# A change to a kernel

A Trainium2 kernel in raw Bass. Each change is traced through the code before it is run; then its result is given, and at the end why.

## The inputs

From the reference program:

~~~python
kernel_name = 'mk_seq_postln_d2_jaxref_r8_7576e4'
~~~

The reference program's inputs, by name, type and shape:

~~~text
L0_attn_x: float32 [2, 1024, 128]
L0_attn_W_K: float32 [16, 64, 128]
L0_attn_W_Q: float32 [16, 64, 128]
L0_attn_W_V: float32 [16, 64, 128]
L0_attn_W_O: float32 [128, 1024]
L0_ffn_W_r: float32 [128, 128]
L0_ffn_W_k: float32 [128, 128]
L0_ffn_W_v: float32 [128, 128]
L0_ffn_mu_r: float32 [128]
L0_ffn_mu_k: float32 [128]
L1_attn_bv_q: float32 [16, 8]
L1_attn_bv_k: float32 [16, 8]
L1_attn_bv_v: float32 [16, 8]
L1_ffn_Wr: float32 [128, 8]
L1_ffn_br: float32 [8]
L1_ffn_W1: float32 [8, 128, 128]
L1_ffn_b1: float32 [8, 128]
L1_ffn_W2: float32 [8, 128, 128]
L1_ffn_b2: float32 [8, 128]
~~~

## The kernel

This version passes the check below. Parts that the changes do not touch are left out, as marked.

~~~python
# ... lines 1 to 4 stand in the diff
ACT = mybir.ActivationFunctionType
AX = mybir.AxisListType
F32 = mybir.dt.float32
F32R = mybir.dt.float32r
BF16 = mybir.dt.bfloat16
P = 128
B = 2
T = 1024
NB = T // P
HALF = 512
PAIRS = 8
DH0 = 64
STEPS = B * PAIRS
# ... lines 18 to 28 left out
    at, users, free = {}, {}, 0
    before = {}
# ... lines 31 to 33 left out
        wide = 2 if isinstance(fill[1], tuple) and fill[1][0] >= 4 else 1
        at[fill] = [(free + n) % SLOTS for n in range(wide)]
        before[fill] = [(users[slot], n) for n, slot in enumerate(at[fill]) if slot in users]
# ... lines 37 to 47 left out
def softmax_attention(nc, psum, x_t, w_kq, w_v, tril, z_t, wo, w_o, w_o_loaded):
    with ExitStack() as ctx:
        def sb(name, shape, dt=F32):
            return ctx.enter_context(nc.sbuf_tensor("a0_" + name, shape, dt))
        def sem(name):
            return ctx.enter_context(nc.semaphore("a0_" + name))
# ... lines 54 to 63 left out
        V_SET = NB * 2 * P
# ... lines 65 to 88 left out
        exp_ready = sem("exp_ready")
# ... lines 90 to 152 left out
            def weigh(s, i):
                pe.wait_ge(v_scaled_ready, place(s, i) + 1)
                if PLACE[i] == 0 and s > 0:
                    pe.wait_ge(z_copied, s)
                w = (i + 1) * P
                for c0, c1 in ((0, min(w, HALF)), (HALF, w)):
                    if c1 <= c0:
                        continue
                    for h in range(2):
                        m = pe.matmul(z_acc[h * DH0:(h + 1) * DH0, c0:c1], v_scaled[i][:, h, :],
                                      e[h][i][:, c0:c1], start=(PLACE[i] == 0),
                                      stop=True, skip_group_check=True)
                m.then_inc(z_steps, 1)
# ... lines 166 to 223 left out
            def exponentials(s, i):
                for h in range(2):
                    act.wait_ge(min_ready, number(s, i, h) + 1)
                    nc.scalar.activation(e[h][i][:, :], e[h][i][:, :], ACT.Exp,
                                         bias=row_min[:, h, i:i + 1], scale=-1.0,
                                         accum_out=row_sum[:, h, i:i + 1]).then_inc(exp_ready, 1)
# ... lines 230 to 340 left out
GB = HALF // P
GROUPS = B * NB // GB
# ... lines 343 to 359 left out
def norm_root(nc, pool, norm, g, minus_half):
    shifted, square, inverse = norm["shifted"][g % 2], norm["square"][g % 2], norm["inverse"][g % 2]
    done, before = norm["root_steps"], g * ROOT_STEPS
    pool.wait_ge(norm["variance_ready"], (g + 1) * GB)
    nc.gpsimd.tensor_scalar(shifted[:, :], norm["moments"][g % 2][:, :, 1], EPS, None, ALU.add).then_inc(done, 1)
    pool.wait_ge(done, before + 1)
    nc.gpsimd.tensor_tensor(inverse[:, :], shifted[:, :], minus_half, ALU.pow).then_inc(done, 1)
    pool.wait_ge(done, before + 2)
    nc.gpsimd.tensor_tensor(square[:, :], inverse[:, :], inverse[:, :], ALU.mult).then_inc(done, 1)
    pool.wait_ge(done, before + 3)
    nc.gpsimd.tensor_tensor(square[:, :], square[:, :], shifted[:, :], ALU.mult).then_inc(done, 1)
    pool.wait_ge(done, before + 4)
    nc.gpsimd.tensor_scalar(square[:, :], square[:, :], -0.5, 1.5, ALU.mult, ALU.add).then_inc(done, 1)
    pool.wait_ge(done, before + 5)
    nc.gpsimd.tensor_tensor(inverse[:, :], inverse[:, :], square[:, :], ALU.mult).then_inc(norm["inverse_ready"], 1)
# ... lines 375 to 383 left out
QUAD = 4
QUADS = B * H1 // QUAD
PARTS = 4
# ... lines 387 to 393 left out
HIGH_HALF_FIRST = 2
RING1 = 6
BEHIND = 2
CHUNKS = [("q", 0), ("k", 0), ("q", 1), ("k", 1)]
STACK_AHEAD_AT = {5: ("q", 0), 6: ("k", 0), 8: ("q", 1)}
# ... lines 399 to 405 stand in the diff
        def sem(name):
            return ctx.enter_context(nc.semaphore("m_" + name))
        bank_a = [psum[:, g * HALF:(g + 1) * HALF] for g in range(GROUPS)]
# ... lines 409 to 411 left out
        def blocks(x):
            return x.rearrange("p (j d) -> p j d", j=GB)
        x2 = sb("x2", [P, B * NB, P])
        work = sb("work", [P, 8 * T])
# ... lines 416 to 420 left out
        mixed = [[in_work() for _ in range(2)] for _ in ("r", "k")]
        gate = [in_work() for _ in range(2)]
        y1 = [blocks(in_work()) for _ in range(2)]
# ... lines 424 to 429 stand in the diff
        w3 = sb("w3", [P, 3, P])
        cols = sb("cols", [P, 8])
# ... lines 432 to 434 left out
        xt_hi, xt_lo = sb("xt_hi", [P, B * T], F32R), sb("xt_lo", [P, B * T], F32R)
        q_stack = [sb(f"q{n}", [P, T], F32R) for n in range(2)]
        k_stack = [sb(f"k{n}", [P, T], F32R) for n in range(2)]
# ... lines 438 to 443 stand in the diff
        out_ready = sem("out_ready")
        x1_ready = sem("x1_ready")
# ... lines 446 to 473 left out
        attn_ready = sem("attn_ready")
# ... lines 475 to 480 stand in the diff
        ident, from_key_on = experts["consts"][:, P:2 * P], experts["consts"][:, 2 * P:3 * P]
        EXPERT_LOADS = len(experts["loads"])
        MU_R, MU_K, SQ, SK, OMR, OMK, SS = range(7)
        block = ctx.enter_context(nc.Block())
        def rows(g):
            return slice(g * GB, (g + 1) * GB)
# ... lines 487 to 498 left out
        def chunk_number(s, chunk):
            return s * len(CHUNKS) + CHUNKS.index(chunk)
        def chunk_bank(s, chunk):
            n = CHUNKS.index(chunk)
# ... lines 503 to 509 stand in the diff
                    eng.wait_ge(y3_ready, s)
            elif engine is nc.gpsimd:
# ... lines 512 to 520 stand in the diff
            engine.tensor_tensor(y3_part, out_rows, x2_part, ALU.add).then_inc(y3_ready, 1)
        @block.sync
        def _(sp):
            sp.dma_start(x1[:, :, :], x_rows).then_inc(x_loaded, 16)
            sp.dma_start(cols[:, 0:4], columns).then_inc(small_loaded, 16)
            sp.dma_start(choice[:, :, :, :, :], choices).then_inc(small_loaded, 16)
            sp.dma_start(sv[:, :], sign_v.partition_broadcast(P)).then_inc(small_loaded, 16)
            sp.dma_start(experts["consts"][:, :], experts["consts_dram"]).then_inc(small_loaded, 16)
            sp.dma_start(w3[:, :, :], w_rkv).then_inc(small_loaded, 16)
# ... lines 530 to 535 left out
        def _(pool):
# ... lines 537 to 551 left out
            norm_root(nc, pool, norm2, 3, minus_half)
            pool.wait_ge(last_part["setup_done"], 1)
            for s in range(QUADS - 1):
# ... lines 555 to 562 stand in the diff
            def project(g, half):
# ... lines 564 to 632 left out
            def scores(s, t):
# ... lines 634 to 641 left out
                for i, q0, width in CUTS[t]:
                    for j in range(QUAD):
                        r = slice(j * ROWS, (j + 1) * ROWS)
                        m = pe.matmul(slot_of(s, t, j // 2)[:, j % 2, col:col + width], k_stack[s % 2][r, i * P:(i + 1) * P],
                                      q_stack[s % 2][r, q0:q0 + width], start=True, stop=True)
# ... lines 647 to 653 stand in the diff
                    pe.wait_ge(stack_ready, (s + 1) * len(CHUNKS))
                if t == HIGH_HALF_FIRST:
                    pe.wait_ge(acc_read[1], s)
                n = tile_number(s, t)
                pe.wait_ge(attn_ready, 2 * n + 2)
                if t in DIAGONALS:
                    pe.wait_ge(masked_ready, masks_done(s, t))
                col = 0
                for i, q0, width in CUTS[t]:
                    for j in range(QUAD):
                        m = pe.matmul(acc[32 * j:32 * j + 32, q0:q0 + width], values[s % 2][:, i, j, :],
                                      a[n % RING1][:, j, col:col + width], start=((i, q0, width) in FIRST_TOUCH), stop=True, skip_group_check=True)
                    col += width
                m.then_inc(steps_done, 1)
            pe.wait_ge(choose_ready, 2)
            pe.wait_ge(split_ready, GROUPS)
            for chunk in CHUNKS:
                stack(0, chunk)
            for s in range(QUADS):
                for t in range(NT):
                    scores(s, t)
                    n = tile_number(s, t) - BEHIND
                    if n >= 0:
                        weigh(n // NT, n % NT)
                    if t in STACK_AHEAD_AT and s < QUADS - 1:
# ... lines 679 to 684 stand in the diff
        @block.scalar
        def _(act):
            def transposed1(g):
                act.wait_ge(x1t_psum, g + 1)
                b, t0 = g // 2, g % 2 * HALF
                nc.scalar.activation(x1t[:, b, 1 + t0:1 + t0 + HALF], bank_b[g], ACT.Copy).then_inc(x1t_ready, 1)
# ... lines 691 to 721 left out
            def attention(s, t, pair):
# ... lines 723 to 726 left out
                nc.scalar.activation(a[n % RING1][:, 2 * pair:2 * pair + 2, 0:width_of(t)], slot_of(s, t, pair), ACT.Sigmoid,
# ... lines 728 to 733 stand in the diff
        @block.vector
        def _(dve):
            def sign(out, x, tmp, n):
# ... lines 737 to 739 left out
                nc.vector.tensor_tensor(out, out, tmp, ALU.subtract).then_inc(signs_ready, 1)
# ... lines 741 to 827 left out
            def stacked(s, chunk):
                dve.wait_ge(stack_psum, chunk_number(s, chunk) + 1)
                what, half = chunk
                to = (q_stack if what == "q" else k_stack)[s % 2][:, half * HALF:half * HALF + HALF]
                nc.vector.tensor_copy(to, chunk_bank(s, chunk)).then_inc(stack_ready, 1)
            def turn(s, half):
                dve.wait_ge(steps_done, tile_number(s, NT - 1 if half else LOW_HALF_DONE) + 1)
                if half == 0 and s > 1:
                    dve.wait_ge(rows_ready, (s - 1) * MOVES)
                cut = slice(half * HALF, (half + 1) * HALF)
                nc.vector.transpose(squares[s % 2][:, cut], acc[:, cut]).then_inc(acc_read[half], 1)
            def statistics3(g):
                dve.wait_ge(y3_ready, (g // (GROUPS // B) + 1) * (QUADS // B))
# ... lines 841 to 849 stand in the diff
                dve.wait_ge(w1_high, 1)
                nc.vector.tensor_tensor(experts["w1_lo"][:, :], experts["w1"][:, :],
                                        experts["w1_hi"][:, :].bitcast(F32), ALU.subtract)
            dve.wait_ge(values_zeroed, 2)
            for chunk in CHUNKS:
# ... lines 855 to 887 stand in the diff
def expert_buffers(nc, ctx, z_t, consts, w_router, b_router, w1, b1, w2, b2):
    def sb(name, shape, dt=F32):
        return ctx.enter_context(nc.sbuf_tensor("e_" + name, shape, dt))
    x = {"consts": sb("consts", [P, 3 * P + E1]), "consts_dram": consts,
# ... lines 892 to 894 left out
         "w1_hi": sb("w1_hi", [P, E1 * P], F32R), "w1_lo": sb("w1_lo", [P, E1 * P], F32R)}
    x["loads"] = [(x["w_router"][:, 0:E1], w_router), (x["b_router"][:, :], b_router.partition_broadcast(P)),
# ... lines 897 to 903 stand in the diff
    def sem(name):
        return ctx.enter_context(nc.semaphore("e_" + name))
    bank = [psum[:, n * HALF:(n + 1) * HALF] for n in range(8)]
    hidden_bank = bank[0], bank[7]
# ... lines 908 to 916 stand in the diff
        return slice(g * GB, (g + 1) * GB)
    def two(name, shape, dt=F32):
        return [sb(f"{name}{n}", shape, dt) for n in range(2)]
    consts_f = experts["consts"]
    ident = consts_f[:, P:2 * P]
    wr, br, b1s, b2s, w2s = (experts[name] for name in ("w_router", "b_router", "b1", "b2", "w2"))
    w1_hi, w1_lo = experts["w1_hi"], experts["w1_lo"]
    upto = sb("upto", [P, P], BF16)
    ones = sb("ones", [P, P], BF16)
    free = iter(range(0, RING1 * 2 * T, HALF))
    def in_z_t(width=HALF):
        starts = [next(free) for _ in range(width // HALF)]
# ... lines 929 to 937 stand in the diff
    tied = two("tied", [P, GB, E1])
    top = two("top", [P, GB])
    gate = two("gate", [P, GB])
    chosen = [sb(f"chosen{g}", [P, GB, E1], BF16) for g in range(GROUPS)]
    earlier = two("earlier", [P, E1], BF16)
    group_sum = sb("group_sum", [P, E1])
    placed = two("placed", [P, GB, E1])
    weight = [sb(f"weight{n}", [P, PAD]) for n in range(GROUPS)]
    weight_t = two("weightt", [PAD, P])
# ... lines 947 to 949 left out
    setup_done = sem("setup_done")
    x3t_psum = sem("x3t_psum")
    x3t_ready = sem("x3t_ready")
    logits_t_psum = sem("logits_t_psum")
    logits_t_ready = sem("logits_t_ready")
    logits_psum = sem("logits_psum")
    routed = [sem(f"routed{g}") for g in range(GROUPS)]
    shifted_ready = sem("shifted_ready")
    exp_ready = sem("exp_ready")
    chosen_ready = sem("chosen_ready")
    group_summed = sem("group_summed")
    earlier_ready = sem("earlier_ready")
    places_psum = sem("places_psum")
    gx_ready = sem("gx_ready")
    gxt_psum = sem("gxt_psum")
    gxt_high = sem("gxt_high")
    gxt_ready = sem("gxt_ready")
    weight_ready = sem("weight_ready")
    weight_psum = sem("weight_psum")
    weight_t_ready = sem("weight_t_ready")
    bias_psum = sem("bias_psum")
    y_ready = sem("y_ready")
# ... lines 972 to 984 left out
    def gpsimd_program(pool):
# ... lines 986 to 988 left out
        nc.gpsimd.tensor_copy(upto[:, :], consts_f[:, 2 * P:3 * P]).then_inc(setup_done, 1)
    def gpsimd_roots(pool):
        for g in range(2, GROUPS):
# ... lines 992 to 1040 stand in the diff
                pe.wait_ge(gxt_high, g + 1)
            if step >= 2:
                pe.wait_ge(hid_ready, step - 1)
            at, w = hidden_bank[step % 2], slice(x * P, (x + 1) * P)
            pe.matmul(at, w1_hi[:, w], gxt_hi[g % 2][:, :], start=True, stop=False)
            pe.matmul(at, w1_lo[:, w], gxt_hi[g % 2][:, :], start=False, stop=False)
            if x == 0:
                pe.wait_ge(gxt_ready, g + 1)
            pe.matmul(at, w1_hi[:, w], gxt_lo[g % 2][:, :], start=False, stop=True).then_inc(hid_psum, 1)
        def output(step):
            pe.wait_ge(hid_ready, step + 1)
            if step >= 2:
                pe.wait_ge(expert_read, step - 1)
            for j in range(GB):
# ... lines 1055 to 1125 stand in the diff
            if step >= 2:
# ... lines 1127 to 1212 stand in the diff
        def combine(step):
            g, x = step // E1, step % E1
            if x == 0:
                dve.wait_ge(y_ready, g + 1)
                dve.wait_ge(weight_ready, g + 1)
# ... lines 1218 to 1225 left out
        def statistics4(g):
            dve.wait_ge(expert_read, (g + 1) * E1)
            if g >= 2:
                dve.wait_ge(final_ready, g - 1)
# ... lines 1230 to 1274 stand in the diff
        z_t = ctx.enter_context(nc.sbuf_tensor("z_t", [P, STEPS * T], F32))
        wo = ctx.enter_context(nc.sbuf_tensor("wo", [P, PAIRS, P], F32))
        w_o_loaded = ctx.enter_context(nc.semaphore("w_o_loaded"))
        softmax_attention(nc, psum, a["x_t"], a["w_kq"], a["w_v"], a["consts"][:, 0:P], z_t, wo, a["w_o"], w_o_loaded)
        y3 = z_t[:, RING1 * 2 * T:RING1 * 2 * T + B * T].rearrange("p (n d) -> p n d", d=P)
        experts = expert_buffers(nc, ctx, z_t, a["consts"], a["w_router"], a["b_router"], a["w1"], a["b1"], a["w2"], a["b2"])
        x3_ready = ctx.enter_context(nc.semaphore("x3_ready"))
        acc_read = [ctx.enter_context(nc.semaphore(f"acc_read{n}")) for n in range(2)]
# ... lines 1283 to 1291 stand in the diff
    from concourse.bass_utils import run_bass_kernel_spmd
    x = {name: np.asarray(value) for name, value in inputs.items()}
    def rows(y):
        return y.reshape(-1, P, y.shape[-1]).transpose(1, 0, 2)
    heads = np.stack([x["L0_attn_W_K"], x["L0_attn_W_Q"], x["L0_attn_W_V"]])
    e1 = x["L1_ffn_W1"].shape[0]
    choices = np.zeros((QUAD, QUAD, DH1, QUAD, 2, 2, QUAD, PARTS, DH1), np.float32)
# ... lines 1299 to 1304 left out
    choices = choices.reshape(P, QUAD, 2, 2, P)
# ... lines 1306 to 1333 left out
~~~

## The check

Each version is built for the chip and then run in the instruction-level simulator with its race detector on. The run must end, and the outputs must be finite and agree with the reference within bounds. A version can fail by a data race, a semaphore race, a deadlock, NaN or inf, wrong values, a read of memory that it has not written, or a refusal by the build. The simulator fills memory that was never written with NaN and refuses most reads of bytes that still belong to an earlier tile.

## Change 1, to the kernel above

~~~diff
--- before.py
+++ after.py
@@ -1,4 +1,5 @@
 from contextlib import ExitStack
+from functools import partial
 import concourse.bass as bass
 from concourse import mybir
 ALU = mybir.AluOpType
@@ -399,7 +400,7 @@
 STACK_OWN_AT = {0: ("k", 1)}
 STACKED_BEFORE = {0: 2, 2: 3, 3: 4}
 MOVES = QUAD * QUAD
-def mix_and_sigmoid_attention(nc, psum, x_rows, wo, w_o_loaded, w_rkv, columns, sign_v, choices, z_t, y3, acc_read, x3_ready, norm3, minus_half, experts, last_part):
+def mix_and_sigmoid_attention(nc, psum, x_rows, wo, w_o_loaded, w_rkv, columns, sign_v, choices, z_t, y3, acc_read, x3_ready, norm3, minus_half, experts, last_part_in):
     with ExitStack() as ctx:
         def sb(name, shape, dt=F32):
             return ctx.enter_context(nc.sbuf_tensor("m_" + name, shape, dt))
@@ -424,6 +425,7 @@
         y2 = [blocks(in_work()) for _ in range(2)]
         k_act = in_work()
         rest = in_work()
+        spare = work[:, 4 * T:7 * T]
         squares = [work[:, n * T:(n + 1) * T] for n in range(2)]
         out_rows = work[:, 2 * T:2 * T + NB * QUAD * DH1].rearrange("p (n j d) -> p n j d", n=NB, j=QUAD)
         a = [z_t[:, n * 2 * T:(n + 1) * 2 * T].rearrange("p (j q) -> p j q", j=QUAD) for n in range(RING1)]
@@ -438,6 +440,7 @@
         choice = sb("choice", [P, QUAD, 2, 2, P])
         choose = sb("choose", [P, QUAD, 2, 2, P], F32R)
         values = [sb(f"v{n}", [P, NB, QUAD, 32]) for n in range(2)]
+        last_part = last_part_in(spare, ctx)
         x_loaded = sem("x_loaded")
         small_loaded = sem("small_loaded")
         setup_done = sem("setup_done")
@@ -475,6 +478,7 @@
         steps_done = sem("steps_done")
         masked_ready = sem("masked_ready")
         rows_ready = sem("rows_ready")
+        last_rows_ready = sem("last_rows_ready")
         y3_ready = sem("y3_ready")
         norm1 = norm_buffers(sb, sem, "norm1")
         norm2 = norm_buffers(sb, sem, "norm2")
@@ -503,7 +507,8 @@
             return psum[:, (4 + n) * HALF:(5 + n) * HALF] if s == 0 else acc[:, 0:HALF]
         def move(eng, engine, s, n):
             j, c = n // QUAD, n % QUAD
-            if n == 0:
+            by_vector = engine is nc.vector
+            if n == 0 or by_vector and n == MOVES // 2:
                 eng.wait_ge(acc_read[0], s + 1)
                 eng.wait_ge(acc_read[1], s + 1)
                 if s > 0:
@@ -512,9 +517,13 @@
                 eng.wait_ge(rows_ready, s * MOVES + n)
             engine.tensor_copy(out_rows[32 * c:32 * c + 32, :, j, :],
                                squares[s % 2][32 * j:32 * j + 32, :].rearrange("p (n c d) -> p n c d", n=NB, c=QUAD)[:, :, c, 0:DH1]
-                               ).then_inc(rows_ready, 1)
+                               ).then_inc(last_rows_ready if by_vector else rows_ready, 1)
         def residual3(eng, engine, s):
-            eng.wait_ge(rows_ready, s * MOVES + MOVES)
+            if engine is nc.vector:
+                eng.wait_ge(last_rows_ready, MOVES // 2)
+                eng.wait_ge(rows_ready, s * MOVES + MOVES // 2)
+            else:
+                eng.wait_ge(rows_ready, s * MOVES + MOVES)
             b, h0 = s // (QUADS // B), s % (QUADS // B) * (QUAD * DH1)
             x2_part, y3_part = (x[:, bass.ds(b * NB, NB), bass.ds(h0, QUAD * DH1)].rearrange("p n (j d) -> p n j d", j=QUAD)
                                 for x in (x2, y3))
@@ -555,8 +564,12 @@
                 for n in range(MOVES):
                     move(pool, nc.gpsimd, s, n)
                 residual3(pool, nc.gpsimd, s)
-            norm_root(nc, pool, norm3, 0, minus_half)
-            norm_root(nc, pool, norm3, 1, minus_half)
+                if s == 3:
+                    norm_root(nc, pool, norm3, 0, minus_half)
+                if s == 4:
+                    norm_root(nc, pool, norm3, 1, minus_half)
+            for n in range(MOVES // 2):
+                move(pool, nc.gpsimd, QUADS - 1, n)
             last_part["roots"](pool)
         @block.tensor
         def _(pe):
@@ -647,7 +660,39 @@
                         if j % 2 and (i, q0, width) == CUTS[t][-1]:
                             m.then_inc(scores_ready, 1)
                     col += width
+            def route(s, t):
+                if (s, t) in ((5, 2), (6, 2), (7, 2)):
+                    pe.wait_ge(acc_read[1], s)
+                if (s, t) == (5, 2):
+                    last_part["turn_x3"](pe, 0)
+                if (s, t) == (5, 3):
+                    last_part["router"](pe, 0)
+                if (s, t) == (6, 2):
+                    last_part["turn_logits"](pe, 0)
+                if (s, t) == (6, 3):
+                    pe.wait_ge(last_part["routed"][0], 1)
+                    last_part["turn_x3"](pe, 1)
+                if (s, t) == (7, 2):
+                    last_part["router"](pe, 1)
+                if (s, t) == (7, 3):
+                    pe.wait_ge(last_part["logits_t_ready"], 2)
+                    last_part["places"](pe, 0)
+                if (s, t) == (7, 5):
+                    pe.wait_ge(acc_read[0], QUADS)
+                    last_part["turn_gx"](pe, 0)
+                if (s, t) == (7, 6):
+                    pe.wait_ge(last_part["gxt_ready"], 1)
+                    last_part["turn_logits"](pe, 1)
+                if (s, t) == (7, 7):
+                    pe.wait_ge(last_part["routed"][1], 1)
+                    last_part["turn_weight"](pe, 0)
             def weigh(s, t):
+                if t == HIGH_HALF_FIRST and s == 5:
+                    pe.wait_ge(last_part["logits_t_ready"], 1)
+                if t == HIGH_HALF_FIRST and s == 6:
+                    pe.wait_ge(last_part["x3t_ready"], 2)
+                if t == HIGH_HALF_FIRST and s == 7:
+                    pe.wait_ge(last_part["routed"][0], 11)
                 if t == 0:
                     pe.wait_ge(values_ready, s + 1)
                     pe.wait_ge(acc_read[0], s)
@@ -679,6 +724,7 @@
                         stack(s + 1, STACK_AHEAD_AT[t])
                     if t in STACK_OWN_AT and s > 0:
                         stack(s, STACK_OWN_AT[t])
+                    route(s, t)
             for t in range(NT - BEHIND, NT):
                 weigh(QUADS - 1, t)
             last_part["tensor"](pe)
@@ -728,6 +774,10 @@
                                      scale=4.0 * DH1 ** -0.5).then_inc(attn_ready, 1)
             for s in range(QUADS):
                 for t in range(NT):
+                    if (s, t) == (6, 6):
+                        last_part["exponentials"](act, 0)
+                    if (s, t) == (7, 8):
+                        last_part["exponentials"](act, 1)
                     for pair in range(2):
                         attention(s, t, pair)
             last_part["scalar"](act)
@@ -841,9 +891,6 @@
                 norm_statistics(nc, dve, norm3, g, y3[:, rows(g), :])
             def apply3(g):
                 norm_apply(nc, dve, norm3, g, y3[:, rows(g), :], y3[:, rows(g), :], x3_ready)
-            def next_stacked(s, chunk):
-                if s < QUADS - 1:
-                    stacked(s + 1, chunk)
             def split_experts():
                 dve.wait_ge(experts_loaded, 16 * EXPERT_LOADS)
                 nc.vector.tensor_copy(experts["w1_hi"][:, :], experts["w1"][:, :]).then_inc(w1_high, 1)
@@ -855,33 +902,64 @@
                 stacked(0, chunk)
             prepare(0, 0)
             for s in range(QUADS):
+                if s == 5:
+                    apply3(0)
+                if s == 6:
+                    apply3(1)
                 if s > 0:
                     stacked(s, ("k", 1))
                 mask(s, 0)
                 if s > 0:
                     turn(s - 1, 1)
                 mask(s, 1)
+                if s == 5:
+                    last_part["copied_x3"](dve, 0)
+                if s == 6:
+                    last_part["choose_logits"](dve, 0)
+                if s == 7:
+                    last_part["copied_logits"](dve, 1)
                 mask(s, 2)
+                if s == 5:
+                    last_part["copied_logits"](dve, 0)
+                if s == 6:
+                    last_part["copied_x3"](dve, 1)
+                if s == 7:
+                    last_part["weigh"](dve, 0)
                 mask(s, 3)
                 turn(s, 0)
-                next_stacked(s, ("q", 0))
+                if s == 2:
+                    split_experts()
+                if s == 6:
+                    last_part["choose_expert"](dve, 0)
                 if s < QUADS - 1:
+                    stacked(s + 1, ("q", 0))
                     prepare(s + 1, (s + 1) % 2)
-                else:
+                    stacked(s + 1, ("k", 0))
+                if s == 4:
                     statistics3(0)
-                    split_experts()
+                if s == 5:
                     statistics3(1)
-                next_stacked(s, ("k", 0))
+                if s == 6:
+                    last_part["scale"](dve, 0)
+                if s == 7:
+                    last_part["accumulate"](dve, 0)
+                    last_part["high_part"](dve, 0)
+                    last_part["low_part"](dve, 0)
+                    last_part["choose_logits"](dve, 1)
+                    last_part["choose_expert"](dve, 1)
+                    last_part["copied_weight"](dve, 0)
                 mask(s, 7)
-                next_stacked(s, ("q", 1))
+                if s < QUADS - 1:
+                    stacked(s + 1, ("q", 1))
                 mask(s, 8)
-            apply3(0)
-            apply3(1)
+            last_part["scale"](dve, 1)
             turn(QUADS - 1, 1)
-            for n in range(MOVES):
-                move(dve, nc.vector, QUADS - 1, n)
-            residual3(dve, nc.vector, QUADS - 1)
-            last_part["vector"](dve)
+            def last_moves():
+                for n in range(MOVES // 2, MOVES):
+                    move(dve, nc.vector, QUADS - 1, n)
+            def last_residual():
+                residual3(dve, nc.vector, QUADS - 1)
+            last_part["vector"](dve, last_moves, last_residual)
 E1 = 8
 CAPACITY = B * T // E1
 PAD = 96
@@ -897,7 +975,7 @@
                   (x["w1"][:, :], w1.rearrange("p e u -> p (e u)")), (x["w2"][:, :, :], w2), (x["b1"][:, :], b1)]
     x["loads"] += [(x["b2"][j * E1:(j + 1) * E1, j * P:(j + 1) * P], b2) for j in range(GB)]
     return x
-def mixture_of_experts(nc, ctx, psum, experts, z_t, y3, acc_read, x3_ready, norm3, minus_half, out):
+def mixture_of_experts(nc, psum, experts, z_t, y3, acc_read, x3_ready, norm3, minus_half, out, spare, ctx):
     N = B * NB
     def sb(name, shape, dt=F32):
         return ctx.enter_context(nc.sbuf_tensor("e_" + name, shape, dt))
@@ -908,9 +986,13 @@
     output_bank = bank[2:4]
     turned_bank = bank[4:6]
     small_bank = bank[6], bank[1]
-    logits_bank = [x[:, 0:P].rearrange("p (j e) -> p j e", j=GB)[:, :, 0:E1] for x in small_bank]
-    places_bank = [x[:, 0:GB * E1].rearrange("p (j e) -> p j e", j=GB) for x in small_bank]
-    weight_bank = [x[0:PAD, 0:P] for x in small_bank]
+    low, high = bank[6], bank[7]
+    x3_bank = [high, high, turned_bank[0], turned_bank[1]]
+    gx_bank = [low, turned_bank[1], turned_bank[0], turned_bank[1]]
+    router_bank = [high, high, small_bank[0], small_bank[1]]
+    logits_bank = [high, low, small_bank[0], small_bank[1]]
+    places_bank = [x[:, 0:GB * E1].rearrange("p (j e) -> p j e", j=GB) for x in (high, small_bank[1], small_bank[0], small_bank[1])]
+    weight_bank = [x[0:PAD, 0:P] for x in (low, small_bank[1], small_bank[0], small_bank[1])]
     def blocks(x):
         return x.rearrange("p (j d) -> p j d", j=GB)
     def rows(g):
@@ -929,9 +1011,9 @@
         return z_t[:, starts[0]:starts[0] + width]
     gxt_hi, gxt_lo = two("gxt_hi", [P, HALF], F32R), two("gxt_lo", [P, HALF], F32R)
     x3 = y3
-    x3t = [in_z_t() for _ in range(2)]
-    logits_t = [in_z_t()[:, 0:P] for _ in range(2)]
-    gx = [blocks(in_z_t()) for _ in range(2)]
+    x3t = [spare[:, n * HALF:(n + 1) * HALF] for n in range(2)]
+    gx = [blocks(spare[:, n * HALF:(n + 1) * HALF]) for n in range(2, 4)]
+    logits_t = [spare[:, 4 * HALF + n * P:4 * HALF + (n + 1) * P] for n in range(2)]
     logits = two("logits", [P, GB, E1])
     ex = two("ex", [P, GB, E1])
     rest = two("rest", [P, GB, E1])
@@ -992,49 +1074,49 @@
             norm_root(nc, pool, norm3, g, minus_half)
         for g in range(GROUPS):
             norm_root(nc, pool, norm4, g, minus_half)
+    def turn_x3(pe, g):
+        pe.wait_ge(x3_ready, g + 1)
+        if g >= 2:
+            pe.wait_ge(y_ready, g - 1)
+        for j in range(GB):
+            m = pe.transpose(x3_bank[g][:, j * P:(j + 1) * P], x3[:, g * GB + j, :], ident)
+        m.then_inc(x3t_psum, 1)
+    def router(pe, g):
+        pe.wait_ge(x3t_ready, g + 1)
+        if g >= 2:
+            pe.wait_ge(weight_t_ready, g - 1)
+        for j in range(GB):
+            m = pe.matmul(router_bank[g][32 * j:32 * j + 32, 0:P], wr[:, :], x3t[g % 2][:, j * P:(j + 1) * P],
+                          start=True, stop=True)
+        m.then_inc(logits_t_psum, 1)
+    def turn_logits(pe, g):
+        pe.wait_ge(logits_t_ready, g + 1)
+        pe.transpose(logits_bank[g][:, 0:P], logits_t[g % 2][:, :], ident).then_inc(logits_psum, 1)
+    def places(pe, g):
+        pe.wait_ge(chosen_ready, g + 1)
+        at = places_bank[g]
+        m = pe.matmul(at, upto[:, :], chosen[g][:, :, :], start=True, stop=True)
+        for back in range(1, GB):
+            m = pe.matmul(at[:, back:GB, :], ones[:, :], chosen[g][:, 0:GB - back, :], start=False, stop=True,
+                          skip_group_check=True)
+        if g >= 1:
+            pe.wait_ge(earlier_ready, g)
+            m = pe.matmul(at, ones[:, :], earlier[g % 2][:, :].unsqueeze(1).broadcast_to([P, GB, E1]), start=False, stop=True,
+                          skip_group_check=True)
+        m.then_inc(places_psum, 1)
+    def turn_gx(pe, g):
+        pe.wait_ge(gx_ready, g + 1)
+        for j in range(GB):
+            m = pe.transpose(gx_bank[g][:, j * P:(j + 1) * P], gx[g % 2][:, j, :], ident)
+        m.then_inc(gxt_psum, 1)
+    def turn_weight(pe, g):
+        pe.wait_ge(weight_ready, g + 1)
+        pe.transpose(weight_bank[g], weight[g][:, :], ident).then_inc(weight_psum, 1)
+    def bias(pe, g):
+        pe.wait_ge(weight_t_ready, g + 1)
+        pe.wait_ge(gxt_ready, g + 1)
+        pe.matmul(turned_bank[g % 2], weight_t[g % 2][:, :], b2s[:, :], start=True, stop=True).then_inc(bias_psum, 1)
     def tensor_program(pe):
-        def turn_x3(g):
-            pe.wait_ge(x3_ready, g + 1)
-            if g >= 2:
-                pe.wait_ge(y_ready, g - 1)
-            for j in range(GB):
-                m = pe.transpose(turned_bank[g % 2][:, j * P:(j + 1) * P], x3[:, g * GB + j, :], ident)
-            m.then_inc(x3t_psum, 1)
-        def router(g):
-            pe.wait_ge(x3t_ready, g + 1)
-            if g >= 2:
-                pe.wait_ge(weight_t_ready, g - 1)
-            for j in range(GB):
-                m = pe.matmul(small_bank[g % 2][32 * j:32 * j + 32, 0:P], wr[:, :], x3t[g % 2][:, j * P:(j + 1) * P],
-                              start=True, stop=True)
-            m.then_inc(logits_t_psum, 1)
-        def turn_logits(g):
-            pe.wait_ge(logits_t_ready, g + 1)
-            pe.transpose(small_bank[g % 2][:, 0:P], logits_t[g % 2][:, :], ident).then_inc(logits_psum, 1)
-        def places(g):
-            pe.wait_ge(chosen_ready, g + 1)
-            at = places_bank[g % 2]
-            m = pe.matmul(at, upto[:, :], chosen[g][:, :, :], start=True, stop=True)
-            for back in range(1, GB):
-                m = pe.matmul(at[:, back:GB, :], ones[:, :], chosen[g][:, 0:GB - back, :], start=False, stop=True,
-                              skip_group_check=True)
-            if g >= 1:
-                pe.wait_ge(earlier_ready, g)
-                m = pe.matmul(at, ones[:, :], earlier[g % 2][:, :].unsqueeze(1).broadcast_to([P, GB, E1]), start=False, stop=True,
-                              skip_group_check=True)
-            m.then_inc(places_psum, 1)
-        def turn_gx(g):
-            pe.wait_ge(gx_ready, g + 1)
-            for j in range(GB):
-                m = pe.transpose(turned_bank[g % 2][:, j * P:(j + 1) * P], gx[g % 2][:, j, :], ident)
-            m.then_inc(gxt_psum, 1)
-        def turn_weight(g):
-            pe.wait_ge(weight_ready, g + 1)
-            pe.transpose(weight_bank[g % 2], weight[g][:, :], ident).then_inc(weight_psum, 1)
-        def bias(g):
-            pe.wait_ge(weight_t_ready, g + 1)
-            pe.wait_ge(gxt_ready, g + 1)
-            pe.matmul(turned_bank[g % 2], weight_t[g % 2][:, :], b2s[:, :], start=True, stop=True).then_inc(bias_psum, 1)
         def hidden(step):
             g, x = step // E1, step % E1
             if x == 0:
@@ -1055,71 +1137,50 @@
                 m = pe.matmul(output_bank[step % 2][:, j * P:(j + 1) * P], hid[step % 2][:, j * P:(j + 1) * P],
                               w2s[:, step % E1, :], start=True, stop=True)
             m.then_inc(expert_psum, 1)
-        turn_x3(0)
-        turn_x3(1)
-        pe.wait_ge(acc_read[0], QUADS)
-        router(0)
-        router(1)
-        turn_logits(0)
-        turn_logits(1)
-        pe.wait_ge(setup_done, 1)
-        places(0)
-        turn_gx(0)
+        hidden(0)
+        bias(pe, 0)
         pe.wait_ge(acc_read[1], QUADS)
-        hidden(0)
-        turn_weight(0)
-        bias(0)
         for step in range(GROUPS * E1):
             g, x = step // E1, step % E1
             if step + 1 < GROUPS * E1:
                 hidden(step + 1)
             output(step)
-            if x == 0 and g + 1 < GROUPS:
-                places(g + 1)
-                turn_gx(g + 1)
+            if x == 2 and g + 1 < GROUPS:
+                places(pe, g + 1)
+                turn_gx(pe, g + 1)
             if x == 5 and g + 1 < GROUPS:
-                turn_weight(g + 1)
+                turn_weight(pe, g + 1)
             if x == 7 and g + 1 < GROUPS:
-                bias(g + 1)
-            for n, at in ((2, 2), (3, 9)):
+                bias(pe, g + 1)
+            for n, at in ((2, 4), (3, 9)):
                 if step == at:
-                    turn_x3(n)
+                    turn_x3(pe, n)
                 if step == at + 1:
-                    router(n)
+                    router(pe, n)
                 if step == at + 2:
-                    turn_logits(n)
+                    turn_logits(pe, n)
+    def exponentials(act, g):
+        act.wait_ge(shifted_ready, g + 1)
+        nc.scalar.activation(ex[g % 2][:, :, :], ex[g % 2][:, :, :], ACT.Sigmoid).then_inc(exp_ready, 1)
     def scalar_program(act):
         def turned_x3(g):
             act.wait_ge(x3t_psum, g + 1)
-            if g >= 2:
-                act.wait_ge(logits_psum, g - 1)
-            nc.scalar.activation(x3t[g % 2][:, :], turned_bank[g % 2], ACT.Copy).then_inc(x3t_ready, 1)
-        def exponentials(g):
-            act.wait_ge(shifted_ready, g + 1)
-            nc.scalar.activation(ex[g % 2][:, :, :], ex[g % 2][:, :, :], ACT.Sigmoid).then_inc(exp_ready, 1)
+            act.wait_ge(logits_psum, g - 1)
+            nc.scalar.activation(x3t[g % 2][:, :], x3_bank[g], ACT.Copy).then_inc(x3t_ready, 1)
         def high_part(g):
             act.wait_ge(gxt_psum, g + 1)
             if g >= 2:
                 act.wait_ge(hid_psum, (g - 1) * E1)
-            nc.scalar.activation(gxt_hi[g % 2][:, :], turned_bank[g % 2], ACT.Copy).then_inc(gxt_high, 1)
+            nc.scalar.activation(gxt_hi[g % 2][:, :], gx_bank[g], ACT.Copy).then_inc(gxt_high, 1)
         def turned_weight(g):
             act.wait_ge(weight_psum, g + 1)
             if g >= 2:
                 act.wait_ge(bias_psum, g - 1)
-            nc.scalar.activation(weight_t[g % 2][:, :], weight_bank[g % 2], ACT.Copy).then_inc(weight_t_ready, 1)
+            nc.scalar.activation(weight_t[g % 2][:, :], weight_bank[g], ACT.Copy).then_inc(weight_t_ready, 1)
         def copied_logits(g):
             act.wait_ge(logits_t_psum, g + 1)
-            if g >= 2:
-                act.wait_ge(logits_psum, g - 1)
-            nc.scalar.activation(logits_t[g % 2][:, :], small_bank[g % 2][:, 0:P], ACT.Copy).then_inc(logits_t_ready, 1)
-        turned_x3(0)
-        turned_x3(1)
-        copied_logits(0)
-        copied_logits(1)
-        exponentials(0)
-        high_part(0)
-        exponentials(1)
-        turned_weight(0)
+            act.wait_ge(logits_psum, g - 1)
+            nc.scalar.activation(logits_t[g % 2][:, :], router_bank[g][:, 0:P], ACT.Copy).then_inc(logits_t_ready, 1)
         for step in range(GROUPS * E1):
             g, x = step // E1, step % E1
             act.wait_ge(hid_psum, step + 1)
@@ -1127,86 +1188,100 @@
                 act.wait_ge(expert_psum, step - 1)
             nc.scalar.activation(hid[step % 2][:, :], hidden_bank[step % 2], ACT.Relu,
                                  bias=b1s[:, x:x + 1]).then_inc(hid_ready, 1)
-            if x == 1 and g + 1 < GROUPS:
+            if x == 3 and g + 1 < GROUPS:
                 high_part(g + 1)
             if x == 5 and g + 1 < GROUPS:
                 turned_weight(g + 1)
-            for n, at in ((2, 2), (3, 9)):
+            for n, at in ((2, 4), (3, 9)):
                 if step == at + 1:
                     turned_x3(n)
                 if step == at + 2:
                     copied_logits(n)
                 if step == at + 4:
-                    exponentials(n)
-    def vector_program(dve):
-        def wide(x):
-            return x[:, :].unsqueeze(2).broadcast_to([P, GB, E1])
+                    exponentials(act, n)
+    def wide(x):
+        return x[:, :].unsqueeze(2).broadcast_to([P, GB, E1])
+    def copied_x3(dve, g):
+        dve.wait_ge(x3t_psum, g + 1)
+        nc.vector.tensor_copy(x3t[g % 2][:, :], x3_bank[g]).then_inc(x3t_ready, 1)
+    def copied_logits(dve, g):
+        dve.wait_ge(logits_t_psum, g + 1)
+        nc.vector.tensor_copy(logits_t[g % 2][:, :], router_bank[g][:, 0:P]).then_inc(logits_t_ready, 1)
+    def high_part(dve, g):
+        dve.wait_ge(gxt_psum, g + 1)
+        nc.vector.tensor_copy(gxt_hi[g % 2][:, :], gx_bank[g]).then_inc(gxt_high, 1)
+    def copied_weight(dve, g):
+        dve.wait_ge(weight_psum, g + 1)
+        nc.vector.tensor_copy(weight_t[g % 2][:, :], weight_bank[g]).then_inc(weight_t_ready, 1)
+    def choose_logits(dve, g):
+        p = g % 2
+        dve.wait_ge(logits_psum, g + 1)
+        nc.vector.tensor_tensor(logits[p][:, :, :], logits_bank[g][:, 0:P].rearrange("p (j e) -> p j e", j=GB)[:, :, 0:E1],
+                                br[:, :].unsqueeze(1).broadcast_to([P, GB, E1]), ALU.add).then_inc(routed[g], 1)
+    def choose_expert(dve, g):
+        p = g % 2
+        dve.wait_ge(routed[g], 1)
+        nc.vector.tensor_reduce(top[p][:, :], logits[p][:, :, :], AX.X, ALU.max).then_inc(routed[g], 1)
+        dve.wait_ge(routed[g], 2)
+        nc.vector.tensor_tensor(ex[p][:, :, :], logits[p][:, :, :], wide(top[p]), ALU.subtract).then_inc(shifted_ready, 1)
+        nc.vector.tensor_tensor(tied[p][:, :, :], logits[p][:, :, :], wide(top[p]), ALU.is_equal).then_inc(routed[g], 1)
+        dve.wait_ge(routed[g], 3)
+        nc.vector.tensor_tensor(tied[p][:, :, :], tied[p][:, :, :],
+                                consts_f[:, 3 * P:3 * P + E1].unsqueeze(1).broadcast_to([P, GB, E1]), ALU.mult).then_inc(routed[g], 1)
+        dve.wait_ge(routed[g], 4)
+        nc.vector.tensor_reduce(top[p][:, :], tied[p][:, :, :], AX.X, ALU.max).then_inc(routed[g], 1)
+        dve.wait_ge(routed[g], 5)
+        nc.vector.tensor_tensor(chosen[g][:, :, :], tied[p][:, :, :], wide(top[p]), ALU.is_equal).then_inc(chosen_ready, 1)
+    def scale(dve, g):
+        p = g % 2
+        dve.wait_ge(exp_ready, g + 1)
+        nc.vector.tensor_scalar(rest[p][:, :, :], ex[p][:, :, :], -1.0, 1.0, ALU.mult, ALU.add).then_inc(routed[g], 1)
+        dve.wait_ge(routed[g], 6)
+        nc.vector.reciprocal(rest[p][:, :, :], rest[p][:, :, :]).then_inc(routed[g], 1)
+        dve.wait_ge(routed[g], 7)
+        nc.vector.tensor_tensor(ex[p][:, :, :], ex[p][:, :, :], rest[p][:, :, :], ALU.mult).then_inc(routed[g], 1)
+        dve.wait_ge(routed[g], 8)
+        nc.vector.tensor_reduce(gate[p][:, :], ex[p][:, :, :], AX.X, ALU.add).then_inc(routed[g], 1)
+        dve.wait_ge(routed[g], 9)
+        nc.vector.reciprocal(gate[p][:, :], gate[p][:, :]).then_inc(routed[g], 1)
+        dve.wait_ge(routed[g], 10)
+        if g >= 2:
+            dve.wait_ge(gxt_psum, g - 1)
+        nc.vector.tensor_tensor(gx[p][:, :, :], x3[:, rows(g), :], gate[p][:, :].unsqueeze(2).broadcast_to([P, GB, P]),
+                                ALU.mult).then_inc(gx_ready, 1)
+    def accumulate(dve, g):
+        after = earlier[(g + 1) % 2]
+        dve.wait_ge(chosen_ready, g + 1)
+        if g >= 1:
+            dve.wait_ge(places_psum, g)
+        nc.vector.tensor_reduce(group_sum[:, :], chosen[g][:, :, :].rearrange("p j e -> p e j"), AX.X,
+                                ALU.add).then_inc(group_summed, 1)
+        dve.wait_ge(group_summed, g + 1)
+        if g == 0:
+            nc.vector.tensor_copy(after[:, :], group_sum[:, :]).then_inc(earlier_ready, 1)
+        else:
+            nc.vector.tensor_tensor(after[:, :], earlier[g % 2][:, :], group_sum[:, :], ALU.add).then_inc(earlier_ready, 1)
+    def weigh(dve, g):
+        p = g % 2
+        dve.wait_ge(places_psum, g + 1)
+        nc.vector.tensor_scalar(placed[p][:, :, :], places_bank[g], float(CAPACITY), None,
+                                ALU.is_lt).then_inc(routed[g], 1)
+        dve.wait_ge(routed[g], 11)
+        nc.vector.tensor_tensor(placed[p][:, :, :], placed[p][:, :, :], chosen[g][:, :, :], ALU.mult).then_inc(routed[g], 1)
+        dve.wait_ge(routed[g], 12)
+        nc.vector.tensor_tensor(weight[g][:, 0:GB * E1].rearrange("p (j e) -> p j e", j=GB), placed[p][:, :, :],
+                                wide(gate[p]), ALU.mult).then_inc(weight_ready, 1)
+    def low_part(dve, g):
+        dve.wait_ge(gxt_high, g + 1)
+        nc.vector.tensor_tensor(gxt_lo[g % 2][:, :], gx_bank[g], gxt_hi[g % 2][:, :].bitcast(F32),
+                                ALU.subtract).then_inc(gxt_ready, 1)
+    def vector_program(dve, last_moves, last_residual):
         def statistics3(g):
             if g >= 2:
                 dve.wait_ge(x3_ready, g - 1)
             norm_statistics(nc, dve, norm3, g, y3[:, rows(g), :])
         def apply3(g):
             norm_apply(nc, dve, norm3, g, y3[:, rows(g), :], x3[:, rows(g), :], x3_ready)
-        def choose(g):
-            p = g % 2
-            dve.wait_ge(logits_psum, g + 1)
-            nc.vector.tensor_tensor(logits[p][:, :, :], logits_bank[g % 2],
-                                    br[:, :].unsqueeze(1).broadcast_to([P, GB, E1]), ALU.add).then_inc(routed[g], 1)
-            dve.wait_ge(routed[g], 1)
-            nc.vector.tensor_reduce(top[p][:, :], logits[p][:, :, :], AX.X, ALU.max).then_inc(routed[g], 1)
-            dve.wait_ge(routed[g], 2)
-            nc.vector.tensor_tensor(ex[p][:, :, :], logits[p][:, :, :], wide(top[p]), ALU.subtract).then_inc(shifted_ready, 1)
-            nc.vector.tensor_tensor(tied[p][:, :, :], logits[p][:, :, :], wide(top[p]), ALU.is_equal).then_inc(routed[g], 1)
-            dve.wait_ge(routed[g], 3)
-            nc.vector.tensor_tensor(tied[p][:, :, :], tied[p][:, :, :],
-                                    consts_f[:, 3 * P:3 * P + E1].unsqueeze(1).broadcast_to([P, GB, E1]), ALU.mult).then_inc(routed[g], 1)
-            dve.wait_ge(routed[g], 4)
-            nc.vector.tensor_reduce(top[p][:, :], tied[p][:, :, :], AX.X, ALU.max).then_inc(routed[g], 1)
-            dve.wait_ge(routed[g], 5)
-            nc.vector.tensor_tensor(chosen[g][:, :, :], tied[p][:, :, :], wide(top[p]), ALU.is_equal).then_inc(chosen_ready, 1)
-        def scale(g):
-            p = g % 2
-            dve.wait_ge(exp_ready, g + 1)
-            nc.vector.tensor_scalar(rest[p][:, :, :], ex[p][:, :, :], -1.0, 1.0, ALU.mult, ALU.add).then_inc(routed[g], 1)
-            dve.wait_ge(routed[g], 6)
-            nc.vector.reciprocal(rest[p][:, :, :], rest[p][:, :, :]).then_inc(routed[g], 1)
-            dve.wait_ge(routed[g], 7)
-            nc.vector.tensor_tensor(ex[p][:, :, :], ex[p][:, :, :], rest[p][:, :, :], ALU.mult).then_inc(routed[g], 1)
-            dve.wait_ge(routed[g], 8)
-            nc.vector.tensor_reduce(gate[p][:, :], ex[p][:, :, :], AX.X, ALU.add).then_inc(routed[g], 1)
-            dve.wait_ge(routed[g], 9)
-            nc.vector.reciprocal(gate[p][:, :], gate[p][:, :]).then_inc(routed[g], 1)
-            dve.wait_ge(routed[g], 10)
-            if g >= 2:
-                dve.wait_ge(gxt_psum, g - 1)
-            nc.vector.tensor_tensor(gx[p][:, :, :], x3[:, rows(g), :], gate[p][:, :].unsqueeze(2).broadcast_to([P, GB, P]),
-                                    ALU.mult).then_inc(gx_ready, 1)
-        def accumulate(g):
-            after = earlier[(g + 1) % 2]
-            dve.wait_ge(chosen_ready, g + 1)
-            if g >= 1:
-                dve.wait_ge(places_psum, g)
-            nc.vector.tensor_reduce(group_sum[:, :], chosen[g][:, :, :].rearrange("p j e -> p e j"), AX.X,
-                                    ALU.add).then_inc(group_summed, 1)
-            dve.wait_ge(group_summed, g + 1)
-            if g == 0:
-                nc.vector.tensor_copy(after[:, :], group_sum[:, :]).then_inc(earlier_ready, 1)
-            else:
-                nc.vector.tensor_tensor(after[:, :], earlier[g % 2][:, :], group_sum[:, :], ALU.add).then_inc(earlier_ready, 1)
-        def weigh(g):
-            p = g % 2
-            dve.wait_ge(places_psum, g + 1)
-            nc.vector.tensor_scalar(placed[p][:, :, :], places_bank[g % 2], float(CAPACITY), None,
-                                    ALU.is_lt).then_inc(routed[g], 1)
-            dve.wait_ge(routed[g], 11)
-            nc.vector.tensor_tensor(placed[p][:, :, :], placed[p][:, :, :], chosen[g][:, :, :], ALU.mult).then_inc(routed[g], 1)
-            dve.wait_ge(routed[g], 12)
-            nc.vector.tensor_tensor(weight[g][:, 0:GB * E1].rearrange("p (j e) -> p j e", j=GB), placed[p][:, :, :],
-                                    wide(gate[p]), ALU.mult).then_inc(weight_ready, 1)
-        def low_part(g):
-            dve.wait_ge(gxt_high, g + 1)
-            nc.vector.tensor_tensor(gxt_lo[g % 2][:, :], turned_bank[g % 2], gxt_hi[g % 2][:, :].bitcast(F32),
-                                    ALU.subtract).then_inc(gxt_ready, 1)
         def begin(g):
             dve.wait_ge(bias_psum, g + 1)
             nc.vector.tensor_tensor(y[:, rows(g), :], blocks(turned_bank[g % 2]), x3[:, rows(g), :], ALU.add).then_inc(y_ready, 1)
@@ -1230,45 +1305,47 @@
             norm_statistics(nc, dve, norm4, g, y[:, rows(g), :])
         def apply4(g):
             norm_apply(nc, dve, norm4, g, y[:, rows(g), :], final[:, rows(g), :], final_ready)
-        dve.wait_ge(setup_done, 1)
-        choose(0)
-        scale(0)
-        choose(1)
-        low_part(0)
-        accumulate(0)
-        weigh(0)
-        scale(1)
-        accumulate(1)
-        statistics3(2)
-        statistics3(3)
         begin(0)
-        apply3(2)
+        last_moves()
+        accumulate(dve, 1)
         for step in range(GROUPS * E1):
             g, x = step // E1, step % E1
             combine(step)
             if step == 1:
+                last_residual()
+                statistics3(2)
+            if step == 2:
+                statistics3(3)
+            if step == 3:
+                apply3(2)
+            if step == 4:
                 apply3(3)
-            if x == 2 and g + 1 < GROUPS:
-                low_part(g + 1)
-            if x == 3 and g + 1 < GROUPS:
-                weigh(g + 1)
+            if x == 4 and g + 1 < GROUPS:
+                low_part(dve, g + 1)
+                weigh(dve, g + 1)
             if x == 1 and g >= 1:
                 statistics4(g - 1)
             if x == 7 and g >= 1:
                 apply4(g - 1)
             if x == 7 and g + 1 < GROUPS:
                 begin(g + 1)
-            for n, at in ((2, 2), (3, 9)):
+            for n, at in ((2, 4), (3, 9)):
                 if step == at + 3:
-                    choose(n)
+                    choose_logits(dve, n)
+                    choose_expert(dve, n)
                 if step == at + 4:
-                    scale(n)
+                    scale(dve, n)
                     if n + 1 < GROUPS:
-                        accumulate(n)
+                        accumulate(dve, n)
         statistics4(GROUPS - 1)
         apply4(GROUPS - 1)
     return {"sync": sync_program, "gpsimd": gpsimd_program, "tensor": tensor_program, "scalar": scalar_program,
-            "vector": vector_program, "setup_done": setup_done, "roots": gpsimd_roots}
+            "vector": vector_program, "setup_done": setup_done, "roots": gpsimd_roots,
+            "turn_x3": turn_x3, "router": router, "turn_logits": turn_logits, "places": places, "turn_gx": turn_gx,
+            "turn_weight": turn_weight, "exponentials": exponentials, "copied_x3": copied_x3, "copied_logits": copied_logits,
+            "choose_logits": choose_logits, "choose_expert": choose_expert, "scale": scale, "accumulate": accumulate,
+            "weigh": weigh, "high_part": high_part, "low_part": low_part, "copied_weight": copied_weight,
+            "routed": routed, "x3t_ready": x3t_ready, "logits_t_ready": logits_t_ready, "gxt_ready": gxt_ready}
 def build(nc, a, out):
     with ExitStack() as ctx:
         psum = ctx.enter_context(nc.psum_tensor("psum", [P, 8 * HALF], F32))
@@ -1283,9 +1360,9 @@
         norm3 = norm_buffers(lambda name, shape: ctx.enter_context(nc.sbuf_tensor(name, shape, F32)),
                              lambda name: ctx.enter_context(nc.semaphore(name)), "norm3")
         minus_half = ctx.enter_context(nc.sbuf_tensor("minus_half", [P, GB], F32))
-        last_part = mixture_of_experts(nc, ctx, psum, experts, z_t, y3, acc_read, x3_ready, norm3, minus_half[:, :], out)
+        last_part_in = partial(mixture_of_experts, nc, psum, experts, z_t, y3, acc_read, x3_ready, norm3, minus_half[:, :], out)
         mix_and_sigmoid_attention(nc, psum, a["x_rows"], wo, w_o_loaded, a["w_rkv"], a["columns"], a["sign_v"], a["choices"], z_t,
-                                  y3, acc_read, x3_ready, norm3, minus_half[:, :], experts, last_part)
+                                  y3, acc_read, x3_ready, norm3, minus_half[:, :], experts, last_part_in)
 def kernel(**inputs):
     import numpy as np
     import concourse.bacc as bacc
~~~

### Trace

1. Diff in order, by hunk.
- Import of `partial`; `last_part_in` replaces `last_part`.
- `spare = work[:, 4*T:7*T]`; `last_part = last_part_in(spare, ctx)`; new semaphore `last_rows_ready`.
- `move`/`residual3`: DVE moves now count on `last_rows_ready`.
- Pool: norm roots 0 and 1 move into the quad loop; Pool takes moves 0..7 of quad 7.
- PE: `route` inserts expert-part work in quads 5 to 7; `weigh` gets three waits.
- ACT: `exponentials` 0 and 1 at (6,6) and (7,8).
- DVE: apply3, copies, choice, scale and weigh are spread over the quads; `split_experts` moves to s=2; the tail gets `last_moves` and `last_residual`.
- Expert part: per-group bank lists; x3t, gx and logits_t in `spare`; helpers hoisted; x3t, logits and places timing shifted; `setup_done` waits removed on PE and DVE.
- `build`: partial call.

2. Call arguments. The partial binds nc through out, then `(spare, ctx)` matches `..., out, spare, ctx`. `spare` holds 6 halves: x3t 0-1, gx 2-3, logits_t in the 256 columns from half 4. `squares` end at 2T and `out_rows` starts there with 256 columns (QUADS = 8 implies DH1 = 8). No overlap in the printed quad-phase buffers; some `in_work` users lie in left-out lines and belong to the projection phase.

3. Does removing `setup_done` expose `upto` and `ones`? Pool waits `last_part["setup_done"]` before its quad loop. `norm_root(norm3, 0)` follows on Pool, apply3(0) needs its result, and PE waits `x3_ready`. The chain covers `places(0)`. `wr` is covered by the `experts_loaded` wait on DVE at s=2, earlier than apply3(0).

4. Banks 6 and 7 are named `low` and `high`; the use of `acc_read` fits them as the accumulator. Bank 7:
- (5,2): waits `acc_read[1]` >= 5, turn_x3(0).
- (5,3): router(0) after `x3t_ready` 1. weigh(5,2) runs at (5,4) after `logits_t_ready` 1.
- (6,2): turn_logits(0). (6,3): `routed[0]` >= 1, turn_x3(1). weigh(6,2) waits `x3t_ready` 2.
- (7,2): router(1). (7,3): `logits_t_ready` 2, places(0). weigh(7,2) waits `routed[0]` 11.
Count for `routed[0]`: choose_logits 1, choose_expert up to 5, scale up to 10, then the read of `places_bank` makes 11. The wait names exactly that read.

5. Bank 6: (7,5) waits `acc_read[0]` 8, turn_gx(0); (7,6) waits `gxt_ready` 1, turn_logits(1); (7,7) waits `routed[1]` 1, turn_weight(0). No stack-ahead runs in quad 7, so the bank is free. router(2) at step 5 waits `weight_t_ready` 1, after DVE copied the weight. Each handover has its wait.

6. Deadlock? DVE at s=5 begins with apply3(0); statistics3(0) ran at s=4 on `y3_ready` >= 4, and Pool's root 0 sits after residual 3. Pool's root 1 sits after residual 4 and needs `variance_ready` 8, given by DVE at s=5. turn(6,0) needs `rows_ready` 80, moves of quad 4, which precede root 1 on Pool. ACT at (6,6) needs choose_expert(0), which follows turn(6,0); that needs weigh(6,2), issued at (6,4), needing only earlier tiles of ACT. At (7,5) PE needs turn(7,0), already behind weigh(7,2). copied_weight(0) needs (7,7), reached without ACT's (7,8). No cycle.

7. Tail banks. turn_gx(1) at step 2 uses bank 5; bias(1) at step 7 waits `gxt_ready` 2; turn_x3(3) at step 9 waits `y_ready` 2. Bank 4: begin(0), turn_x3(2) at step 4 after `y_ready` 1, turn_gx(2) at step 10 after `gx_ready` 3. Bank 1: places(1), weight 1, router(3) after `weight_t_ready` 2. ACT high_part(1) at step 3 finds `gxt_psum` 2 from PE step 2. `hidden(1)` uses bank 7 after `acc_read[1]` 8. Ordered.

8. Split moves of quad 7. DVE n=8 takes the `acc_read` waits and `y3_ready` >= 7, so Pool's residuals through quad 6 are done. `residual3` waits `last_rows_ready` 8 and `rows_ready` 7*16+8 = 120; Pool's moves 0..7 give 120. Separate semaphores keep each wait's increments apart.

9. What follows the DVE residual? At step 1:
`last_residual()` then `statistics3(2)`.
The residual ends in `engine.tensor_tensor(y3_part, out_rows, x2_part, ALU.add).then_inc(y3_ready, 1)`. For s=7, b=1: it writes y3 rows 8..15, the last 32 columns, making `y3_ready` 8. The expert part's `statistics3(2)` does only `dve.wait_ge(x3_ready, g - 1)`, that is >= 1, then `norm_statistics` over `y3[:, rows(2), :]`, rows 8..11. Is any wait between them on `y3_ready` 8? None is printed. `x3_ready` >= 1 was met back in quad 5.

10. Could the same queue order it? The Trainium skill's VectorE page says the DRAIN does not make a same-engine read-after-write safe without a semaphore. In the old code choose(0), scale(0), accumulate and weigh, with waits on later DVE increments (`routed` and so on), stood between the residual and `statistics3(2)`; completing those implied the residual had completed. That whole run is removed from this gap. The quad-phase `statistics3` carries its own `y3_ready` wait before `norm_statistics`, while this one does not. The body of `norm_statistics` is in left-out lines, but it is given no y3 semaphore argument other than `norm3`; the printed lines order nothing.

11. Other same-engine pairs: accumulate waits `chosen_ready`, choose_expert waits `routed[g]` 1, low_part waits `gxt_high`, moves and residual have `last_rows_ready`. apply3(2) at step 3 comes two combines later. They hold.

12. Weighing. Handover of banks 6 and 7 and the engine order hold. The one open access is the DVE write of y3 by residual 7 read next on DVE by `statistics3(2)`, with no wait for that write in between, on every schedule. A race detector that demands a semaphore for such pairs, as the code's habit of waiting suggests, would report a data race before any wrong value is compared.

Verdict before the run: it fails with a data race (chance of passing: 14 in 100).

### Result

The version failed with a data race.

~~~text
RaceCondition: Single-core race (core 0)
READ(z_t) without proper synchronization with prior op WRITE(z_t) which is DVE instruction #1003, but this READ is only synchronized with DVE instructions through #998.
Prior Instruction I-8076 : DVE TensorTensor wait:S[m_rows_ready]>=120 out=[dt.float32@z_t_set+13408:[[16384, 128], [128, 8], [1, 32]]] in=[dt.float32@m_work_set+2048:[[8192, 128], [1, 256]], dt.float32@m_x2_set+1120:[[2048, 128], [128, 8], [1, 32]]] op=AluOpType.add  update:S[m_y3_ready]++1
Current Instruction I-8078 : DVE BNStats wait:S[x3_ready]>=1 out=[dt.float32@norm3_stats0_set:[[24, 128], [1, 6]]] in=[dt.float32@z_t_set+13312:[[16384, 128], [1, 128]]]  update:S[norm3_stats_ready]++1
~~~

## Trying a fix

Step 9 found this. I-8076 is `last_residual()`'s add, update `m_y3_ready`. I-8078 is `statistics3(2)`'s first BNStats, waiting only `x3_ready` >= 1; both touch `z_t`. A `y3_ready` wait right after the residual covers groups 2 and 3 together.

~~~diff
--- before.py
+++ after.py
@@ -960,4 +960,5 @@
             def last_residual():
                 residual3(dve, nc.vector, QUADS - 1)
+                dve.wait_ge(y3_ready, QUADS)
             last_part["vector"](dve, last_moves, last_residual)
 E1 = 8
~~~

Pool gives seven increments of `y3_ready` and this residual the eighth, so a count of 8 proves all y3 writes complete before either later `statistics3` reads rows 8 to 15. The increment is issued before the wait, and Pool's seven are already required by the DVE moves, so no new deadlock is expected. No buffer is added. The remaining risk is a second race among the moved helpers or left-out buffers, hidden behind this one. Chance of passing: 85 in 100.

The patched version passed the check.

The run confirms that `dve.wait_ge(y3_ready, QUADS)` removes the reported race and that no other check fails in the simulator; the patched version was not run on a chip. The patch cures the fault. It gives up no part of the change, only the chance for `statistics3(2)` to start before the residual has completed. The wait could also stand in the expert part's `statistics3`, if `y3_ready` were passed to it.

## Why change 1 failed

The read needs a wait or an explicit drain that proves the write complete; a wait does so, for example, if it counts the write's own increment, or one that a later DVE compute instruction makes. The race detector asks this even of two instructions on one engine, as of these two on DVE. Before the change `choose(0)`, `scale(0)` and later calls stood between the two, with waits on increments made by DVE instructions after the residual.

For a copy out of the tile just written, the Trainium skill measured stale data at the writer's tail (a `[P,1]` scalar operand was stale in every element), whereas row 8 is written first here, so whether a chip would read stale data here is unclear; it was not run on one.

The trace in hindsight. Step 9 decided it, by finding no wait for `y3_ready` 8 between the residual and `statistics3(2)`; step 10 named what had protected the pair and why queue order does not. Step 6 placed turn(6,0) behind weigh(6,2), which rests on the left-out value of `LOW_HALF_DONE`. The pass of the patched version, with one added wait, settles for the simulator the doubts on banks, deadlock and the split moves in steps 4 to 8.

To carry over. When work is moved out from between a Vector write and a Vector read of the same bytes, list the waits that leave with it and check that one remaining before the read, or an explicit drain, proves the write complete, for example by counting the write's own increment or that of a later Vector compute instruction.
